# A change to a kernel

A Trainium2 kernel in raw Bass. Each change is traced through the code before it is run; then its result is given, and at the end why.

## The inputs

From the reference program:

~~~python
kernel_name = 'mk_cond_resid_d2_seqx_r8_7426c0'
~~~

The reference program's inputs, by name, type and shape:

~~~text
x: float32 [64, 32, 512]
itok_B_0_7: int32 [64]
itok_B_4_50: int32 [64]
L0_cond_W: float32 [512, 512]
L0_cond_Wr: float32 [8, 512]
L0_cond_A: float32 [8, 16, 512]
L0_cond_B: float32 [8, 512, 16]
L1_cond_A: float32 [64, 512, 16]
L1_cond_B: float32 [64, 16, 512]
~~~

## The kernel

This version passes the check below. Parts that the changes do not touch are left out, as marked.

~~~python
from contextlib import ExitStack
import concourse.bass as bass
from concourse import mybir
P = 128
F32 = mybir.dt.float32
F32R = mybir.dt.float32r
BF16 = mybir.dt.bfloat16
I32 = mybir.dt.int32
U32 = mybir.dt.uint32
ALU = mybir.AluOpType
ACT = mybir.ActivationFunctionType
LANG_BIAS = 5.0
SCALING0 = 32.0 / 16.0
WARM = 6
def two_block_kernel(nc, x, id_table, w, aw, b0, a1, b1, out, *, tokens_per_batch,
                     experts, rank, adapters):
    _, NB, K, TB = x.shape
    D = K * P
    AWN = aw.shape[2]
    H = experts * rank
    TILES = TB // P
    BPG = P // rank
    GT = BPG * tokens_per_batch
    GPB = TB // GT
    NG = NB * GPB
    CW = 32
    CT = P // CW
    BPT = CW // rank
    NT = BPT * tokens_per_batch
    assert H == P and GPB == 2 and K == 4 and TILES == 4 and TILES // 2 * AWN <= 512
    SLOTS = 2 * GPB
    with ExitStack() as ctx:
        def sb(name, shape, dt=F32):
            return ctx.enter_context(nc.sbuf_tensor(name, shape, dt))
        def psum(name):
            return ctx.enter_context(nc.psum_tensor(name, [P, 512], F32))
        def sem(name):
            return ctx.enter_context(nc.semaphore(name))
        xs = sb("xs", [P, NB, K, TB])
        x_hi, x_lo = sb("x_hi", [P, 2, K, TB], F32R), sb("x_lo", [P, 2, K, TB], F32R)
        ws = sb("ws", [P, K, K, P])
        w_hi, w_lo = sb("w_hi", [P, K, K, P], F32R), sb("w_lo", [P, K, K, P], F32R)
        aws = sb("aws", [P, K, AWN])
        b0s = sb("b0s", [P, D])
        b0_hi, b0_lo = sb("b0_hi", [P, D], F32R), sb("b0_lo", [P, D], F32R)
        rows = sb("rows", [P, SLOTS, D])
        b1s = sb("b1s", [P, NG, BPG * rank, K])
        a1_ops = sb("a1_ops", [P, SLOTS, 2, D], F32R)
        a1_hi, a1_rest = sb("a1_hi", [P, GPB, D], F32R), sb("a1_rest", [P, GPB, D])
        logits = sb("logits", [P, TILES, experts])
        top = sb("top", [P, TILES, 8])
        top_at = sb("top_at", [P, TILES, 8], U32)
# ... lines 53 to 58 left out
        picked_w = sb("picked_w", [P, TILES, 2, experts])
        gate = sb("gate", [P, TILES, experts])
        gated = sb("gated", [P, TILES, H])
        gt_hi, gt_lo = sb("gt_hi", [P, TB], F32R), sb("gt_lo", [P, TB], F32R)
        down = sb("down", [P, GPB, GT])
        down_ops = sb("down_ops", [P, SLOTS, 2, GT], F32R)
        zeros = sb("zeros", [P, 512], BF16)
# ... lines 66 to 68 left out
        own_in_half = sb("own_in_half", [P, BPG // 2])
        expert_no = sb("expert_no", [P, experts])
        part_no = sb("part_no", [P, 1], I32)
        rank_no = sb("rank_no", [P, 1], I32)
        IDS = NG + NG * BPG
        ids = sb("ids", [P, IDS + NB * TILES], I32)
        adapter_ids, language_ids = ids[:, 0:IDS], ids[:, IDS:]
        wrap = sb("wrap", [P, IDS], I32)
        wrapped = sb("wrapped", [P, IDS], I32)
        clamped = sb("clamped", [P, IDS], I32)
        row_base = sb("row_base", [P, NG], I32)
        row_at = sb("row_at", [P, NG], I32)
        is_language = sb("is_language", [P, NB, TILES, experts])
        main = [psum(f"main{i}") for i in range(4)]
        aw_ps = [psum(f"aw_ps{i}") for i in range(2)]
        side = [psum(f"side{i}") for i in range(2)]
        ids_loaded = sem("ids_loaded")
        x0_loaded = [sem(f"x0_loaded{c}") for c in range(K)]
        x_loaded = [None] + [sem(f"x_loaded{t}") for t in range(1, NB)]
        w_loaded = [sem(f"w_loaded{c}") for c in range(K)]
        aw_loaded = [sem("aw_loaded0"), sem("aw_loaded_rest")]
# ... lines 90 to 93 left out
        const_step, const_ready = sem("const_step"), sem("const_ready")
        x_lo_ready, a1_lo_ready, w_lo_ready = sem("x_lo_ready"), sem("a1_lo_ready"), sem("w_lo_ready")
        w_hi_ready, b0_hi_ready = sem("w_hi_ready"), sem("b0_hi_ready")
        x_hi_ready, a1_hi_ready, a1_packed = sem("x_hi_ready"), sem("a1_hi_ready"), sem("a1_packed")
        gt_hi_ready, down_hi_ready = sem("gt_hi_ready"), sem("down_hi_ready")
# ... lines 99 to 102 left out
        gt_lo_ready = sem("gt_lo_ready")
        down_ready, down_lo_ready = sem("down_ready"), sem("down_lo_ready")
        pads_ready = sem("pads_ready")
        gap_ready, gated_ready = sem("gap_ready"), sem("gated_ready")
        x2_ready, row_at_ready, clamped_ready = sem("x2_ready"), sem("row_at_ready"), sem("clamped_ready")
        vector_step, index_step = sem("vector_step"), sem("index_step")
        rank_ready = sem("rank_ready")
        aw_done, base_done, lora_done = sem("aw_done"), sem("base_done"), sem("lora_done")
        gt_done, down_done, up_done = sem("gt_done"), sem("down_done"), sem("up_done")
        PARTS = K * GPB
        up_banks = main[2:] + side[:1] + aw_ps + side[:1] + aw_ps
        EARLY = 5
        last_banks = main + side + aw_ps
        last_x1_banks = [main[K - 1], aw_ps[0]]
        halves = [slice(0, P // 2), slice(P // 2, P)]
        def packed(g):
            return g // GPB < NB - 1
        def h_parts(u):
            if u == 0:
                banks, n = [side[1], side[0]] + aw_ps, 1
            else:
                banks, n = aw_ps, TILES // 2
            return [(slice(i * n, (i + 1) * n), bank[:, 0:n * AWN].rearrange("p (j n) -> p j n", j=n))
                    for i, bank in enumerate(banks)]
        block = ctx.enter_context(nc.Block())
        @block.sync
        def _(sp):
            for c in range(K):
                sp.dma_start(xs[:, 0, c, :], x[:, 0, c, :]).then_inc(x0_loaded[c], 16)
            sp.dma_start(ws[:, 0], w[:, 0]).then_inc(w_loaded[0], 16)
            sp.wait_ge(x0_loaded[1], 16)
            sp.dma_start(ws[:, 1], w[:, 1]).then_inc(w_loaded[1], 16)
            sp.dma_start(ids[:], id_table).then_inc(ids_loaded, 16)
            sp.wait_ge(x0_loaded[2], 16)
            sp.dma_start(ws[:, 2], w[:, 2]).then_inc(w_loaded[2], 16)
            sp.dma_start(b0s[:], b0).then_inc(b0_loaded, 16)
            sp.wait_ge(x0_loaded[3], 16)
            sp.dma_start(ws[:, 3], w[:, 3]).then_inc(w_loaded[3], 16)
            sp.dma_start(xs[:, 1], x[:, 1]).then_inc(x_loaded[1], 16)
            def load_b1(g):
                _, ids = nc.values_load_multi_w_load_instructions(
                    clamped[0:1, NG + g * BPG:NG + (g + 1) * BPG], engines=[mybir.EngineType.SP], min_val=0,
                    max_val=adapters - 1, skip_runtime_bounds_check_because="GpSimd clamped them")
                for b, adapter in enumerate(ids):
                    sp.dma_start(b1s[:, g, b * rank:(b + 1) * rank],
                                 b1[bass.ds(adapter, 1)].rearrange("a p (r k) -> p (a r) k", k=K))\
                      .then_inc(b1_loaded[g], 16)
            sp.wait_ge(clamped_ready, 1)
            for t in range(NB):
                for g in range(t * GPB, (t + 1) * GPB):
                    load_b1(g)
                if t + 2 < NB:
                    sp.dma_start(xs[:, t + 2], x[:, t + 2]).then_inc(x_loaded[t + 2], 16)
            for t in range(NB - 1):
                for c in range(K):
                    sp.wait_ge(x2_ready, t * PARTS + (c + 1) * GPB)
                    sp.dma_start(out[:, t, c, :], xs[:, t, c, :]).then_inc(stored, 16)
            for s in range(GPB):
                n = slice(s * GT, (s + 1) * GT)
                for c in range(2, K + 1, 2):
                    sp.wait_ge(x2_ready, (NB - 1) * PARTS + s * K + c)
                    sp.dma_start(out[:, NB - 1, c - 2:c, n], xs[:, NB - 1, c - 2:c, n]).then_inc(stored, 16)
            sp.wait_ge(stored, 16 * (K * (NB - 1) + GPB * K // 2))
        @block.gpsimd
        def _(pool):
# ... lines 168 to 238 left out
        def _(act):
# ... lines 240 to 243 left out
            def round_hi(dst, src, ready):
                nc.scalar.activation(dst, src, ACT.Copy).then_inc(ready, 1)
# ... lines 246 to 248 left out
            def x_half(t, c):
                if t == 0:
                    act.wait_ge(x0_loaded[c], 16)
                elif c == 0:
                    act.wait_ge(x_loaded[t], 16)
                    if t >= 2:
                        act.wait_ge(base_done, (t - 1) * K)
                round_hi(x_hi[:, t % 2, c], xs[:, t, c], x_hi_ready)
            def a1_half(g):
                act.wait_ge(rows_loaded[g], 16)
                if g >= SLOTS:
                    act.wait_ge(up_done, PARTS * (g // GPB - 1))
                s = g % SLOTS
                if packed(g):
                    if g >= GPB:
                        act.wait_ge(a1_lo_ready, g - GPB + 1)
                    round_hi(a1_hi[:, g % GPB], rows[:, s], a1_hi_ready)
                else:
                    round_hi(a1_ops[:, s, 0], rows[:, s], a1_hi_ready)
            def pack_a1(g):
                act.wait_ge(a1_lo_ready, g + 1)
                s = g % SLOTS
                for h, own in enumerate(halves):
                    nc.scalar.activation(a1_ops[own, s, h], a1_hi[own, g % GPB], ACT.Copy)
                    last = nc.scalar.activation(a1_ops[halves[1 - h], s, h], a1_rest[own, g % GPB], ACT.Copy)
                last.then_inc(a1_packed, 1)
            def exp_gap(u):
                act.wait_ge(gap_ready, u + 1)
                nc.scalar.activation(gap_exp[:], gap[:], ACT.Exp).then_inc(exp_ready, 1)
            def gt_half(u):
                act.wait_ge(gt_done, u + 1)
                if u >= 1:
                    act.wait_ge(lora_done, u * K)
                round_hi(gt_hi[:], side[1][:], gt_hi_ready)
            def down_half(g):
                act.wait_ge(down_ready, g + 1)
                if g >= SLOTS:
                    act.wait_ge(up_done, PARTS * (g // GPB - 1))
                s = g % SLOTS
                if packed(g):
                    for to in (0, 1):
                        for h, own in enumerate(halves):
                            last = nc.scalar.activation(down_ops[halves[h ^ to], s, h, 0:GT // 2],
                                                        down[own, g % GPB, 0:GT // 2], ACT.Copy)
                        last.then_inc(down_hi_ready, 1)
                else:
                    round_hi(down_ops[:, s, 0], down[:, g % GPB], down_hi_ready)
# ... lines 296 to 299 left out
            exp_gap(0)
            act.wait_ge(b0_loaded, 16)
            round_hi(b0_hi[:], b0s[:], b0_hi_ready)
            for c in range(K):
                x_half(1, c)
            gt_half(0)
            for t in range(NB - 1):
                if t == 0:
                    for g in range(GPB):
                        a1_half(g)
                    for g in range(GPB):
                        pack_a1(g)
                exp_gap(t + 1)
                for g in range(t * GPB, (t + 1) * GPB):
                    down_half(g)
                gt_half(t + 1)
                for g in range((t + 1) * GPB, (t + 2) * GPB):
                    a1_half(g)
                if t + 2 < NB:
                    for c in range(K):
                        x_half(t + 2, c)
                    for g in range((t + 1) * GPB, (t + 2) * GPB):
# ... lines 322 to 325 left out
        def _(dve):
            steps = [0]
            def then_wait(instruction):
                steps[0] += 1
                instruction.then_inc(vector_step, 1)
                dve.wait_ge(vector_step, steps[0])
            def split_lo(dst, src, hi, ready):
                nc.vector.tensor_tensor(dst, src, hi.bitcast(F32), ALU.subtract).then_inc(ready, 1)
            def top_two(u):
                dve.wait_ge(aw_done, u + 1)
                for j, h in h_parts(u):
                    last = nc.vector.scalar_tensor_tensor(logits[:, j], is_language[:, u, j], LANG_BIAS,
                                                          h[:, :, H:AWN], ALU.mult, ALU.add)
                then_wait(last)
                for j in range(TILES):
                    last = nc.vector.max(top[:, j], logits[:, j])
                then_wait(last)
                nc.vector.tensor_tensor(gap[:], top[:, :, 1], top[:, :, 0], ALU.subtract).then_inc(gap_ready, 1)
            def pick():
                for j in range(TILES):
                    last = nc.vector.max_index(top_at[:, j], top[:, j], logits[:, j])
                then_wait(last)
                then_wait(nc.vector.tensor_tensor(
                    picked[:], top_at[:, :, 0:2].unsqueeze(3).broadcast_to([P, TILES, 2, experts]),
                    expert_no[:].unsqueeze(1).unsqueeze(1).broadcast_to([P, TILES, 2, experts]), ALU.is_equal))
            def gate_h(u):
                dve.wait_ge(exp_ready, u + 1)
                then_wait(nc.vector.tensor_scalar(denom[:], gap_exp[:], 1.0, None, ALU.add))
                then_wait(nc.vector.reciprocal(inv[:], denom[:]))
                nc.vector.tensor_scalar(weight[:, :, 0], inv[:], SCALING0, None, ALU.mult)
                then_wait(nc.vector.scalar_tensor_tensor(weight[:, :, 1], gap_exp[:], SCALING0, inv[:],
                                                         ALU.mult, ALU.mult))
                then_wait(nc.vector.tensor_tensor(
                    picked_w[:], picked[:], weight[:].unsqueeze(3).broadcast_to([P, TILES, 2, experts]), ALU.mult))
                then_wait(nc.vector.tensor_tensor(gate[:], picked_w[:, :, 0], picked_w[:, :, 1], ALU.add))
                if u >= 1:
                    dve.wait_ge(gt_done, u)
                for j, h in h_parts(u):
                    last = nc.vector.tensor_tensor(
                        gated[:, j].rearrange("p j (e r) -> p j e r", e=experts),
                        h[:, :, 0:H].rearrange("p j (e r) -> p j e r", e=experts),
                        gate[:, j].unsqueeze(3).broadcast_to([P, j.stop - j.start, experts, rank]), ALU.mult)
                    if j.stop in (TILES // 2, TILES):
                        last.then_inc(gated_ready, 1)
            def add_x1(t, c):
                dve.wait_ge(lora_done, t * K + c + 1)
                nc.vector.tensor_tensor(xs[:, t, c], main[c][:], xs[:, t, c], ALU.add).then_inc(x1_ready, 1)
            def add_x1_last(s):
                n = slice(s * GT, (s + 1) * GT)
                dve.wait_ge(lora_done, NB * K + s)
                nc.vector.tensor_tensor(xs[:, NB - 1, K - 1, n], last_x1_banks[s][:, 0:GT], xs[:, NB - 1, K - 1, n],
                                        ALU.add).then_inc(x1_ready, 1)
            def mask_down(g):
                dve.wait_ge(down_done, g + 1)
                tiles, own = (CT // 2, own_in_half) if packed(g) else (CT, own_batch)
                spread = [P, tiles, BPT, tokens_per_batch]
                nc.vector.tensor_tensor(
                    down[:, g % GPB, 0:tiles * NT].rearrange("p (j b n) -> p j b n", j=tiles, b=BPT),
                    side[g % 2][:, 0:NT].rearrange("p (b n) -> p b n", b=BPT).unsqueeze(1).broadcast_to(spread),
                    own[:].rearrange("p (j b) -> p j b", j=tiles).unsqueeze(3).broadcast_to(spread),
                    ALU.mult).then_inc(down_ready, 1)
            def down_rest(g):
                s = g % SLOTS
                if packed(g):
                    dve.wait_ge(down_hi_ready, 2 * g + 1)
                    for h, own in enumerate(halves):
                        last = nc.vector.tensor_tensor(
                            down_ops[own, s, h, GT // 2:], down[own, g % GPB, 0:GT // 2],
                            down_ops[own, s, h, 0:GT // 2].bitcast(F32), ALU.subtract)
                    last.then_inc(down_lo_ready, 1)
                else:
                    dve.wait_ge(down_hi_ready, NG - GPB + g + 1)
                    split_lo(down_ops[:, s, 1], down[:, g % GPB], down_ops[:, s, 0], down_lo_ready)
            def gt_rest(u):
                dve.wait_ge(gt_hi_ready, u + 1)
                split_lo(gt_lo[:], side[1][:], gt_hi[:], gt_lo_ready)
            def add_x2_last(s, c):
                n = slice(s * GT, (s + 1) * GT)
                dve.wait_ge(up_done, (NB - 1) * PARTS + s * K + c + 1)
                nc.vector.tensor_tensor(xs[:, NB - 1, c, n], last_banks[s * K + c][:, 0:GT], xs[:, NB - 1, c, n],
                                        ALU.add).then_inc(x2_ready, 1)
            def add_x2(t, parts):
                def one(i, part):
                    c, s = divmod(i, GPB)
                    to = xs[:, t, c, s * GT:(s + 1) * GT].rearrange("p (h n) -> p h n", h=2)
                    return nc.vector.tensor_tensor(
                        to, up_banks[i][:].rearrange("p (h q n) -> p h q n", h=2, q=2)[:, :, part], to, ALU.add)
                for i in parts:
                    dve.wait_ge(up_done, t * PARTS + i + 1)
                    last = one(i, 0)
                then_wait(last)
                for i in parts:
                    one(i, 1).then_inc(x2_ready, 1)
            def w_rest(c):
                dve.wait_ge(w_hi_ready, c)
                split_lo(w_lo[:, c], ws[:, c], w_hi[:, c], w_lo_ready)
            nc.vector.memset(zeros[:], 0.0).then_inc(zeros_ready, 1)
            for h in range(2):
                nc.vector.memset(down_ops[halves[1 - h], :, h, GT // 2:].bitcast(F32), 0.0).then_inc(pads_ready, 1)
            dve.wait_ge(const_ready, 1)
            nc.vector.tensor_scalar(rank_no[:], part_no[:], rank - 1, None, ALU.bitwise_and).then_inc(rank_ready, 1)
            dve.wait_ge(const_ready, 4)
            nc.vector.tensor_tensor(own_in_half[:], own_batch[:, 0:BPG // 2], own_batch[:, BPG // 2:],
                                    ALU.add).then_inc(vector_step, 1)
            steps[0] += 1
            def x0_rest(c):
                dve.wait_ge(x_hi_ready, c + 1)
                split_lo(x_lo[:, 0, c], xs[:, 0, c], x_hi[:, 0, c], x0_lo_ready)
            x0_rest(0)
            x0_rest(1)
            dve.wait_ge(w_loaded[0], 16)
            nc.vector.tensor_copy(w_hi[:, 0], ws[:, 0]).then_inc(w0_hi_ready, 1)
            dve.wait_ge(w0_hi_ready, 1)
            split_lo(w_lo[:, 0], ws[:, 0], w_hi[:, 0], w0_lo_ready)
            x0_rest(2)
            x0_rest(3)
            dve.wait_ge(ids_loaded, 16)
            then_wait(nc.vector.tensor_tensor(
                is_language[:].rearrange("p t j e -> p (t j) e"),
                language_ids.unsqueeze(2).broadcast_to([P, NB * TILES, experts]),
                expert_no[:].unsqueeze(1).broadcast_to([P, NB * TILES, experts]), ALU.is_equal))
            w_rest(1)
            top_two(0)
            pick()
            w_rest(2)
            w_rest(3)
            gate_h(0)
            dve.wait_ge(b0_hi_ready, 1)
            split_lo(b0_lo[:], b0s[:], b0_hi[:], b0_lo_ready)
            gt_rest(0)
            for t in range(NB):
                more = t + 1 < NB
                for c in range(K):
                    if c == 2 and t >= 1:
                        add_x2(t - 1, range(EARLY, PARTS))
                    if c == (K - 1 if t else 1) and more:
                        top_two(t + 1)
                    if more or c < K - 1:
                        add_x1(t, c)
                if more:
                    pick()
                    for g in range(t * GPB, (t + 1) * GPB):
                        mask_down(g)
                    gate_h(t + 1)
                    for g in range(t * GPB, (t + 1) * GPB):
                        down_rest(g)
                    gt_rest(t + 1)
                    for i in range(0, EARLY, 2):
                        add_x2(t, range(i, min(i + 2, EARLY)))
            add_x1_last(0)
            mask_down(NG - 2)
# ... lines 477 to 484 left out
        def _(pe):
            def base(t, c):
                if c == 0:
                    pe.wait_ge(w0_hi_ready, 1)
                else:
                    pe.wait_ge(w_hi_ready, c)
                if t >= 1:
                    if c < 2:
                        pe.wait_ge(x1_ready, (t - 1) * K + c + 1)
                    else:
                        pe.wait_ge(x2_ready, (t - 1) * PARTS + c - 1)
                base_products(t, c, main[c][:], slice(0, TB))
# ... lines 497 to 515 left out
            def lora(t, c):
                if c == 0:
                    pe.wait_ge(gt_hi_ready, t + 1)
                    pe.wait_ge(b0_hi_ready, 1)
                    pe.wait_ge(b0_lo_ready, 1)
                    pe.wait_ge(gt_lo_ready, t + 1)
                lora_products(c, main[c][:], slice(0, TB))
            def lora_products(c, out_ap, n):
                m = slice(c * P, (c + 1) * P)
                nc.tensor.matmul(out_ap, b0_hi[:, m], gt_hi[:, n], start=False, stop=False)
                nc.tensor.matmul(out_ap, b0_lo[:, m], gt_hi[:, n], start=False, stop=False)
                nc.tensor.matmul(out_ap, b0_hi[:, m], gt_lo[:, n], start=False, stop=True).then_inc(lora_done, 1)
            def base_last(s):
                pe.wait_ge(x2_ready, (NB - 2) * PARTS + (K - 2 if s == 0 else PARTS - 1))
                base_products(NB - 1, K - 1, last_x1_banks[s][:, 0:GT], slice(s * GT, (s + 1) * GT))
            def lora_last(s):
                lora_products(K - 1, last_x1_banks[s][:, 0:GT], slice(s * GT, (s + 1) * GT))
            def aw_product(u, j, k):
                h = [h[:, j - js.start] for js, h in h_parts(u) if js.start <= j < js.stop][0]
                return nc.tensor.matmul(h, xs[:, u, k, j * P:(j + 1) * P], aws[:, k], start=(k == 0), stop=(k == K - 1))
            def aw_first():
                for k in range(K):
                    if k <= 1:
                        pe.wait_ge(aw_loaded[k], 16)
                    pe.wait_ge(x0_loaded[k], 16)
                    for j in range(TILES):
                        last = aw_product(0, j, k)
                last.then_inc(aw_done, 1)
            def aw_tiles(u):
                pe.wait_ge(x_loaded[u], 16)
                pe.wait_ge(gated_ready, u * 2)
                if u >= 2:
                    pe.wait_ge(x2_ready, (u - 1) * PARTS)
                for j in range(TILES):
                    for k in range(K):
                        last = aw_product(u, j, k)
                last.then_inc(aw_done, 1)
            def gt_transposes(u):
                pe.wait_ge(gated_ready, u * 2 + 1)
                if u == 0:
                    pe.wait_ge(const_ready, 3)
                else:
                    pe.wait_ge(down_ready, u * GPB)
                for j in range(TILES):
                    if j == TILES // 2:
                        pe.wait_ge(gated_ready, u * 2 + 2)
                    last = nc.tensor.transpose(side[1][:, j * P:(j + 1) * P], gated[:, j], ident[:])
                last.then_inc(gt_done, 1)
            def down_part(g, k):
                t, s = g // GPB, g % GPB
                if t == NB - 1 and k == K - 1:
                    pe.wait_ge(x1_ready, NB * K + s)
                else:
                    pe.wait_ge(x1_ready, t * K + k + 1)
                if k == 0:
                    pe.wait_ge(b1_loaded[g], 16 * BPG)
                    if s == 1:
                        pe.wait_ge(gt_lo_ready, t + 1)
                    elif t >= 1:
                        pe.wait_ge(x2_ready, t * PARTS)
                for j in range(CT):
                    n = s * GT + j * NT
                    last = nc.tensor.matmul(side[s][j * CW:(j + 1) * CW, 0:NT], b1s[:, g, j * CW:(j + 1) * CW, k],
                                            xs[:, t, k, n:n + NT], start=(k == 0), stop=(k == K - 1),
                                            tile_position=(0, j * CW))
                if k == K - 1:
                    last.then_inc(down_done, 1)
            def up(t, i):
                bank = up_banks[i]
                c, s = divmod(i, GPB)
                g, a = t * GPB + s, (t * GPB + s) % SLOTS
                if i < GPB:
                    pe.wait_ge(a1_packed, g + 1)
                    pe.wait_ge(down_hi_ready, 2 * g + 2)
                    pe.wait_ge(down_lo_ready, g + 1)
                    pe.wait_ge(pads_ready, 2)
                if bank in main:
                    pe.wait_ge(x1_ready, t * K + main.index(bank) + 1)
                if i >= EARLY:
                    pe.wait_ge(x2_ready, t * PARTS + up_banks.index(bank) + 1)
                for h in range(2):
                    last = nc.tensor.matmul(bank[:, h * GT:(h + 1) * GT], a1_ops[:, a, h, c * P:(c + 1) * P],
                                            down_ops[:, a, h], start=True, stop=True)
                last.then_inc(up_done, 1)
            def up_last(s, c):
                g, a, m = NG - GPB + s, (NG - GPB + s) % SLOTS, slice(c * P, (c + 1) * P)
# ... lines 602 to 615 left out
            base(0, 0)
            base(0, 1)
            base(0, 2)
            gt_transposes(0)
            base(0, 3)
            for c in range(K):
                if c == 1:
                    aw_tiles(1)
                lora(0, c)
            for t in range(NB - 1):
                for k in range(K - 1):
                    down_part(t * GPB, k)
                    down_part(t * GPB + 1, k)
                down_part(t * GPB, K - 1)
                down_part(t * GPB + 1, K - 1)
                base(t + 1, 0)
                gt_transposes(t + 1)
                base(t + 1, 1)
                for i in range(EARLY):
                    up(t, i)
# ... lines 636 to 640 left out
                lora(t + 1, 2)
                if t + 2 < NB:
                    base(t + 1, 3)
                    aw_tiles(t + 2)
                    lora(t + 1, 3)
            base_last(0)
            lora_last(0)
# ... lines 648 to 656 left out
def kernel(x, itok_B_0_7, itok_B_4_50, L0_cond_W, L0_cond_Wr, L0_cond_A, L0_cond_B, L1_cond_A, L1_cond_B):
# ... lines 658 to 662 left out
    adapter, language = np.asarray(itok_B_4_50), np.asarray(itok_B_0_7)
    B, T, D = x.shape
    E, R, _ = a0.shape
    NA = a1.shape[0]
    K, TB = D // P, 512
    NB = B * T // TB
    arrays = {
        "x_t": x.reshape(NB, TB, K, P).transpose(3, 0, 2, 1),
        "id_table": np.concatenate([np.repeat(adapter.reshape(-1, P // R).T, R, axis=0),
                                    np.broadcast_to(adapter.reshape(1, B), (P, B)),
                                    np.repeat(language.reshape(-1, P // T).T, T, axis=0)], axis=1),
        "w_t": w.reshape(K, P, K, P).transpose(3, 0, 2, 1),
        "aw_t": np.concatenate([a0.reshape(E * R, D), wr]).T.reshape(K, P, -1).transpose(1, 0, 2),
        "b0_t": b0.transpose(0, 2, 1).reshape(E * R, D),
# ... lines 677 to 681 left out
    aps = [nc.dram_tensor(k, v.shape, mybir.dt.from_np(v.dtype), kind="ExternalInput").ap() for k, v in arrays.items()]
    out = nc.dram_tensor("out_t", arrays["x_t"].shape, F32, kind="ExternalOutput").ap()
# ... lines 684 to 687 left out
~~~

## The check

Each version is built for the chip and then run in the instruction-level simulator with its race detector on. The run must end, and the outputs must be finite and agree with the reference within bounds. A version can fail by a data race, a semaphore race, a deadlock, NaN or inf, wrong values, a read of memory that it has not written, or a refusal by the build. The simulator fills memory that was never written with NaN and refuses most reads of bytes that still belong to an earlier tile. The race detector takes semaphore waits and drains, with what follows from them, as order. Queue order serves between TensorE's matmuls and transposes, except in the row-tile case below; on another engine it does not order a compute instruction's write after an earlier compute instruction's read, whatever the distance. It also counts as data races, when nothing orders them, two engines on one PSUM bank and 32-partition quadrant, reads included; two matmuls from different row tiles of one tiling mode into one bank and quadrant; and two Pool instructions in which different Q7 cores both read or both write the same 16 partitions, the cores being counted from each operand's start partition. A wait on an engine's compute instruction covers its earlier compute instructions. Most reads of SBUF or PSUM bytes last written under another tensor's name are refused, padding included.

## Change 1, to the kernel above

~~~diff
--- before.py
+++ after.py
@@ -41,6 +41,7 @@
         ws = sb("ws", [P, K, K, P])
         w_hi, w_lo = sb("w_hi", [P, K, K, P], F32R), sb("w_lo", [P, K, K, P], F32R)
         aws = sb("aws", [P, K, AWN])
+        aw_hi, aw_lo = sb("aw_hi", [P, K, H], F32R), sb("aw_lo", [P, K, H], F32R)
         b0s = sb("b0s", [P, D])
         b0_hi, b0_lo = sb("b0_hi", [P, D], F32R), sb("b0_lo", [P, D], F32R)
         rows = sb("rows", [P, SLOTS, D])
@@ -59,6 +60,11 @@
         picked_w = sb("picked_w", [P, TILES, 2, experts])
         gate = sb("gate", [P, TILES, experts])
         gated = sb("gated", [P, TILES, H])
+        logits_t = sb("logits_t", [P, TILES, CW])
+        logits_b = sb("logits_b", [P, TILES, CW])
+        gate_t = sb("gate_t", [P, NB - 1, CW])
+        gate_rows = sb("gate_rows", [P, NB - 1, TB])
+        gate_dram = nc.dram_tensor("gate_rows_t", (NB - 1, experts, TB), F32, kind="Internal").ap()
         gt_hi, gt_lo = sb("gt_hi", [P, TB], F32R), sb("gt_lo", [P, TB], F32R)
         down = sb("down", [P, GPB, GT])
         down_ops = sb("down_ops", [P, SLOTS, 2, GT], F32R)
@@ -69,16 +75,20 @@
         own_in_half = sb("own_in_half", [P, BPG // 2])
         expert_no = sb("expert_no", [P, experts])
         part_no = sb("part_no", [P, 1], I32)
+        quadrant_no = sb("quadrant_no", [P, 1], I32)
         rank_no = sb("rank_no", [P, 1], I32)
         IDS = NG + NG * BPG
         ids = sb("ids", [P, IDS + NB * TILES], I32)
-        adapter_ids, language_ids = ids[:, 0:IDS], ids[:, IDS:]
+        adapter_ids, language_ids = ids[:, 0:IDS], ids[:, IDS:IDS + TILES]
+        block_language = ids[:, IDS + TILES:]
         wrap = sb("wrap", [P, IDS], I32)
         wrapped = sb("wrapped", [P, IDS], I32)
         clamped = sb("clamped", [P, IDS], I32)
         row_base = sb("row_base", [P, NG], I32)
         row_at = sb("row_at", [P, NG], I32)
-        is_language = sb("is_language", [P, NB, TILES, experts])
+        is_language = sb("is_language", [P, TILES, experts])
+        row_expert = sb("row_expert", [P, 1])
+        is_block_language = sb("is_block_language", [P, NB - 1, TILES])
         main = [psum(f"main{i}") for i in range(4)]
         aw_ps = [psum(f"aw_ps{i}") for i in range(2)]
         side = [psum(f"side{i}") for i in range(2)]
@@ -104,26 +114,27 @@
         down_ready, down_lo_ready = sem("down_ready"), sem("down_lo_ready")
         pads_ready = sem("pads_ready")
         gap_ready, gated_ready = sem("gap_ready"), sem("gated_ready")
+        aw_hi_ready, aw_lo_ready = sem("aw_hi_ready"), sem("aw_lo_ready")
+        logits_done, logits_taken = sem("logits_done"), sem("logits_taken")
+        h_done, gated_t_ready, gate_t_ready = sem("h_done"), sem("gated_t_ready"), sem("gate_t_ready")
+        gate_written = sem("gate_written")
+        gate_spread = [None] + [sem(f"gate_spread{u}") for u in range(1, NB)]
         x2_ready, row_at_ready, clamped_ready = sem("x2_ready"), sem("row_at_ready"), sem("clamped_ready")
         vector_step, index_step = sem("vector_step"), sem("index_step")
         rank_ready = sem("rank_ready")
         aw_done, base_done, lora_done = sem("aw_done"), sem("base_done"), sem("lora_done")
         gt_done, down_done, up_done = sem("gt_done"), sem("down_done"), sem("up_done")
         PARTS = K * GPB
-        up_banks = main[2:] + side[:1] + aw_ps + side[:1] + aw_ps
+        h_bank, logits_bank = aw_ps
+        up_banks = main[2:] + side + [logits_bank, h_bank] + side
         EARLY = 5
         last_banks = main + side + aw_ps
         last_x1_banks = [main[K - 1], aw_ps[0]]
         halves = [slice(0, P // 2), slice(P // 2, P)]
         def packed(g):
             return g // GPB < NB - 1
-        def h_parts(u):
-            if u == 0:
-                banks, n = [side[1], side[0]] + aw_ps, 1
-            else:
-                banks, n = aw_ps, TILES // 2
-            return [(slice(i * n, (i + 1) * n), bank[:, 0:n * AWN].rearrange("p (j n) -> p j n", j=n))
-                    for i, bank in enumerate(banks)]
+        def h_parts():
+            return [(j, bank[:, 0:AWN]) for j, bank in enumerate([side[1], side[0]] + aw_ps)]
         block = ctx.enter_context(nc.Block())
         @block.sync
         def _(sp):
@@ -147,16 +158,35 @@
                     sp.dma_start(b1s[:, g, b * rank:(b + 1) * rank],
                                  b1[bass.ds(adapter, 1)].rearrange("a p (r k) -> p (a r) k", k=K))\
                       .then_inc(b1_loaded[g], 16)
-            sp.wait_ge(clamped_ready, 1)
-            for t in range(NB):
-                for g in range(t * GPB, (t + 1) * GPB):
-                    load_b1(g)
-                if t + 2 < NB:
-                    sp.dma_start(xs[:, t + 2], x[:, t + 2]).then_inc(x_loaded[t + 2], 16)
-            for t in range(NB - 1):
+            def spread_gates(u):
+                sp.wait_ge(gate_t_ready, u)
+                sp.dma_start(gate_dram[u - 1].rearrange("e (q i) -> q e i", i=CW), gate_t[:, u - 1])\
+                  .then_inc(gate_written, 16)
+                sp.wait_ge(gate_written, 16 * u)
+                sp.dma_start(gate_rows[:, u - 1], gate_dram[u - 1].unsqueeze(1).broadcast_to([experts, rank, TB]))\
+                  .then_inc(gate_spread[u], 16)
+            def store(t):
                 for c in range(K):
                     sp.wait_ge(x2_ready, t * PARTS + (c + 1) * GPB)
                     sp.dma_start(out[:, t, c, :], xs[:, t, c, :]).then_inc(stored, 16)
+            sp.wait_ge(clamped_ready, 1)
+            load_b1(0)
+            sp.dma_start(xs[:, 2], x[:, 2]).then_inc(x_loaded[2], 16)
+            load_b1(1)
+            spread_gates(1)
+            sp.wait_ge(down_done, GPB)
+            load_b1(2)
+            load_b1(3)
+            sp.dma_start(xs[:, 3], x[:, 3]).then_inc(x_loaded[3], 16)
+            spread_gates(2)
+            load_b1(4)
+            load_b1(5)
+            store(0)
+            spread_gates(3)
+            load_b1(6)
+            load_b1(7)
+            store(1)
+            store(2)
             for s in range(GPB):
                 n = slice(s * GT, (s + 1) * GT)
                 for c in range(2, K + 1, 2):
@@ -276,10 +306,13 @@
                 act.wait_ge(gap_ready, u + 1)
                 nc.scalar.activation(gap_exp[:], gap[:], ACT.Exp).then_inc(exp_ready, 1)
             def gt_half(u):
-                act.wait_ge(gt_done, u + 1)
-                if u >= 1:
+                if u == 0:
+                    act.wait_ge(gt_done, 1)
+                    round_hi(gt_hi[:], side[1][:], gt_hi_ready)
+                else:
+                    act.wait_ge(gated_t_ready, u)
                     act.wait_ge(lora_done, u * K)
-                round_hi(gt_hi[:], side[1][:], gt_hi_ready)
+                    round_hi(gt_hi[:], h_bank[:], gt_hi_ready)
             def down_half(g):
                 act.wait_ge(down_ready, g + 1)
                 if g >= SLOTS:
@@ -300,21 +333,25 @@
             exp_gap(0)
             act.wait_ge(b0_loaded, 16)
             round_hi(b0_hi[:], b0s[:], b0_hi_ready)
+            act.wait_ge(aw_loaded[0], 16)
+            act.wait_ge(aw_loaded[1], 16)
+            round_hi(aw_hi[:], aws[:, :, 0:H], aw_hi_ready)
             for c in range(K):
                 x_half(1, c)
             gt_half(0)
+            exp_gap(1)
+            for g in range(GPB):
+                a1_half(g)
+            for g in range(GPB):
+                pack_a1(g)
             for t in range(NB - 1):
-                if t == 0:
-                    for g in range(GPB):
-                        a1_half(g)
-                    for g in range(GPB):
-                        pack_a1(g)
-                exp_gap(t + 1)
                 for g in range(t * GPB, (t + 1) * GPB):
                     down_half(g)
-                gt_half(t + 1)
+                if t + 2 < NB:
+                    exp_gap(t + 2)
                 for g in range((t + 1) * GPB, (t + 2) * GPB):
                     a1_half(g)
+                gt_half(t + 1)
                 if t + 2 < NB:
                     for c in range(K):
                         x_half(t + 2, c)
@@ -331,24 +368,37 @@
                 dve.wait_ge(vector_step, steps[0])
             def split_lo(dst, src, hi, ready):
                 nc.vector.tensor_tensor(dst, src, hi.bitcast(F32), ALU.subtract).then_inc(ready, 1)
-            def top_two(u):
-                dve.wait_ge(aw_done, u + 1)
-                for j, h in h_parts(u):
-                    last = nc.vector.scalar_tensor_tensor(logits[:, j], is_language[:, u, j], LANG_BIAS,
-                                                          h[:, :, H:AWN], ALU.mult, ALU.add)
-                then_wait(last)
+            def top_two(logit):
                 for j in range(TILES):
-                    last = nc.vector.max(top[:, j], logits[:, j])
+                    last = nc.vector.max(top[:, j], logit(j))
                 then_wait(last)
                 nc.vector.tensor_tensor(gap[:], top[:, :, 1], top[:, :, 0], ALU.subtract).then_inc(gap_ready, 1)
-            def pick():
+            def token_logits():
+                dve.wait_ge(aw_done, 1)
+                for j, h in h_parts():
+                    last = nc.vector.scalar_tensor_tensor(logits[:, j], is_language[:, j], LANG_BIAS, h[:, H:AWN],
+                                                          ALU.mult, ALU.add)
+                then_wait(last)
+            def block_logits(u):
+                dve.wait_ge(logits_done, u)
+                nc.vector.scalar_tensor_tensor(
+                    logits_t[:], is_block_language[:, u - 1].unsqueeze(2).broadcast_to([P, TILES, CW]), LANG_BIAS,
+                    logits_bank[:, 0:P].rearrange("p (b i) -> p b i", b=TILES), ALU.mult, ALU.add)\
+                    .then_inc(logits_taken, 1)
+                dve.wait_ge(logits_taken, u)
+                then_wait(nc.vector.transpose(logits_b[:], logits_t[:]))
+            def logit_0(j):
+                return logits[:, j]
+            def logit_b(b):
+                return logits_b[:, b, CW - experts:CW]
+            def pick(logit):
                 for j in range(TILES):
-                    last = nc.vector.max_index(top_at[:, j], top[:, j], logits[:, j])
+                    last = nc.vector.max_index(top_at[:, j], top[:, j], logit(j))
                 then_wait(last)
                 then_wait(nc.vector.tensor_tensor(
                     picked[:], top_at[:, :, 0:2].unsqueeze(3).broadcast_to([P, TILES, 2, experts]),
                     expert_no[:].unsqueeze(1).unsqueeze(1).broadcast_to([P, TILES, 2, experts]), ALU.is_equal))
-            def gate_h(u):
+            def gates(u):
                 dve.wait_ge(exp_ready, u + 1)
                 then_wait(nc.vector.tensor_scalar(denom[:], gap_exp[:], 1.0, None, ALU.add))
                 then_wait(nc.vector.reciprocal(inv[:], denom[:]))
@@ -359,14 +409,20 @@
                     picked_w[:], picked[:], weight[:].unsqueeze(3).broadcast_to([P, TILES, 2, experts]), ALU.mult))
                 then_wait(nc.vector.tensor_tensor(gate[:], picked_w[:, :, 0], picked_w[:, :, 1], ALU.add))
                 if u >= 1:
-                    dve.wait_ge(gt_done, u)
-                for j, h in h_parts(u):
+                    nc.vector.transpose(gate_t[:, u - 1], gate[:].rearrange("p b e -> p (b e)")).then_inc(
+                        gate_t_ready, 1)
+            def gate_h():
+                for j, h in h_parts():
                     last = nc.vector.tensor_tensor(
-                        gated[:, j].rearrange("p j (e r) -> p j e r", e=experts),
-                        h[:, :, 0:H].rearrange("p j (e r) -> p j e r", e=experts),
-                        gate[:, j].unsqueeze(3).broadcast_to([P, j.stop - j.start, experts, rank]), ALU.mult)
-                    if j.stop in (TILES // 2, TILES):
+                        gated[:, j].rearrange("p (e r) -> p e r", e=experts),
+                        h[:, 0:H].rearrange("p (e r) -> p e r", e=experts),
+                        gate[:, j].unsqueeze(2).broadcast_to([P, experts, rank]), ALU.mult)
+                    if j + 1 in (TILES // 2, TILES):
                         last.then_inc(gated_ready, 1)
+            def gate_h_t(u):
+                dve.wait_ge(h_done, u)
+                dve.wait_ge(gate_spread[u], 16)
+                nc.vector.tensor_tensor(h_bank[:], h_bank[:], gate_rows[:, u - 1], ALU.mult).then_inc(gated_t_ready, 1)
             def add_x1(t, c):
                 dve.wait_ge(lora_done, t * K + c + 1)
                 nc.vector.tensor_tensor(xs[:, t, c], main[c][:], xs[:, t, c], ALU.add).then_inc(x1_ready, 1)
@@ -398,7 +454,9 @@
                     split_lo(down_ops[:, s, 1], down[:, g % GPB], down_ops[:, s, 0], down_lo_ready)
             def gt_rest(u):
                 dve.wait_ge(gt_hi_ready, u + 1)
-                split_lo(gt_lo[:], side[1][:], gt_hi[:], gt_lo_ready)
+                if u >= 1:
+                    dve.wait_ge(lora_done, u * K)
+                split_lo(gt_lo[:], (h_bank if u else side[1])[:], gt_hi[:], gt_lo_ready)
             def add_x2_last(s, c):
                 n = slice(s * GT, (s + 1) * GT)
                 dve.wait_ge(up_done, (NB - 1) * PARTS + s * K + c + 1)
@@ -424,6 +482,10 @@
                 nc.vector.memset(down_ops[halves[1 - h], :, h, GT // 2:].bitcast(F32), 0.0).then_inc(pads_ready, 1)
             dve.wait_ge(const_ready, 1)
             nc.vector.tensor_scalar(rank_no[:], part_no[:], rank - 1, None, ALU.bitwise_and).then_inc(rank_ready, 1)
+            nc.vector.tensor_scalar(quadrant_no[:], part_no[:], CW - 1, None, ALU.bitwise_and).then_inc(vector_step, 1)
+            steps[0] += 1
+            dve.wait_ge(vector_step, steps[0])
+            then_wait(nc.vector.tensor_scalar(row_expert[:], quadrant_no[:], float(experts - CW), None, ALU.add))
             dve.wait_ge(const_ready, 4)
             nc.vector.tensor_tensor(own_in_half[:], own_batch[:, 0:BPG // 2], own_batch[:, BPG // 2:],
                                     ALU.add).then_inc(vector_step, 1)
@@ -440,36 +502,51 @@
             x0_rest(2)
             x0_rest(3)
             dve.wait_ge(ids_loaded, 16)
+            nc.vector.tensor_tensor(
+                is_block_language[:].rearrange("p u b -> p (u b)"), block_language,
+                row_expert[:].broadcast_to([P, (NB - 1) * TILES]), ALU.is_equal).then_inc(vector_step, 1)
+            steps[0] += 1
             then_wait(nc.vector.tensor_tensor(
-                is_language[:].rearrange("p t j e -> p (t j) e"),
-                language_ids.unsqueeze(2).broadcast_to([P, NB * TILES, experts]),
-                expert_no[:].unsqueeze(1).broadcast_to([P, NB * TILES, experts]), ALU.is_equal))
+                is_language[:], language_ids.unsqueeze(2).broadcast_to([P, TILES, experts]),
+                expert_no[:].unsqueeze(1).broadcast_to([P, TILES, experts]), ALU.is_equal))
             w_rest(1)
-            top_two(0)
-            pick()
+            token_logits()
+            top_two(logit_0)
+            pick(logit_0)
             w_rest(2)
             w_rest(3)
-            gate_h(0)
+            gates(0)
+            gate_h()
             dve.wait_ge(b0_hi_ready, 1)
             split_lo(b0_lo[:], b0s[:], b0_hi[:], b0_lo_ready)
+            dve.wait_ge(aw_hi_ready, 1)
+            split_lo(aw_lo[:], aws[:, :, 0:H], aw_hi[:], aw_lo_ready)
+            block_logits(1)
+            top_two(logit_b)
             gt_rest(0)
+            pick(logit_b)
             for t in range(NB):
                 more = t + 1 < NB
                 for c in range(K):
                     if c == 2 and t >= 1:
                         add_x2(t - 1, range(EARLY, PARTS))
-                    if c == (K - 1 if t else 1) and more:
-                        top_two(t + 1)
                     if more or c < K - 1:
                         add_x1(t, c)
                 if more:
-                    pick()
                     for g in range(t * GPB, (t + 1) * GPB):
                         mask_down(g)
-                    gate_h(t + 1)
+                    if t == 0:
+                        gates(1)
+                    if t + 2 < NB:
+                        block_logits(t + 2)
+                        top_two(logit_b)
+                        pick(logit_b)
                     for g in range(t * GPB, (t + 1) * GPB):
                         down_rest(g)
+                    gate_h_t(t + 1)
                     gt_rest(t + 1)
+                    if t + 2 < NB:
+                        gates(t + 2)
                     for i in range(0, EARLY, 2):
                         add_x2(t, range(i, min(i + 2, EARLY)))
             add_x1_last(0)
@@ -526,39 +603,54 @@
                 nc.tensor.matmul(out_ap, b0_lo[:, m], gt_hi[:, n], start=False, stop=False)
                 nc.tensor.matmul(out_ap, b0_hi[:, m], gt_lo[:, n], start=False, stop=True).then_inc(lora_done, 1)
             def base_last(s):
-                pe.wait_ge(x2_ready, (NB - 2) * PARTS + (K - 2 if s == 0 else PARTS - 1))
+                pe.wait_ge(x2_ready, (NB - 2) * PARTS + up_banks.index(last_x1_banks[s]) + 1)
                 base_products(NB - 1, K - 1, last_x1_banks[s][:, 0:GT], slice(s * GT, (s + 1) * GT))
             def lora_last(s):
                 lora_products(K - 1, last_x1_banks[s][:, 0:GT], slice(s * GT, (s + 1) * GT))
-            def aw_product(u, j, k):
-                h = [h[:, j - js.start] for js, h in h_parts(u) if js.start <= j < js.stop][0]
-                return nc.tensor.matmul(h, xs[:, u, k, j * P:(j + 1) * P], aws[:, k], start=(k == 0), stop=(k == K - 1))
             def aw_first():
                 for k in range(K):
                     if k <= 1:
                         pe.wait_ge(aw_loaded[k], 16)
                     pe.wait_ge(x0_loaded[k], 16)
+                    for j, h in h_parts():
+                        last = nc.tensor.matmul(h, xs[:, 0, k, j * P:(j + 1) * P], aws[:, k], start=(k == 0),
+                                                stop=(k == K - 1))
+                last.then_inc(aw_done, 1)
+            def logits_product(u):
+                pe.wait_ge(x_loaded[u], 16)
+                if u == 1:
+                    pe.wait_ge(gated_ready, 2)
+                elif u == 2:
+                    pe.wait_ge(logits_taken, 1)
+                else:
+                    pe.wait_ge(x2_ready, (u - 3) * PARTS + up_banks.index(logits_bank) + 1)
+                for k in range(K):
                     for j in range(TILES):
-                        last = aw_product(0, j, k)
-                last.then_inc(aw_done, 1)
-            def aw_tiles(u):
-                pe.wait_ge(x_loaded[u], 16)
-                pe.wait_ge(gated_ready, u * 2)
-                if u >= 2:
-                    pe.wait_ge(x2_ready, (u - 1) * PARTS)
-                for j in range(TILES):
-                    for k in range(K):
-                        last = aw_product(u, j, k)
-                last.then_inc(aw_done, 1)
-            def gt_transposes(u):
-                pe.wait_ge(gated_ready, u * 2 + 1)
-                if u == 0:
-                    pe.wait_ge(const_ready, 3)
-                else:
-                    pe.wait_ge(down_ready, u * GPB)
+                        last = nc.tensor.matmul(logits_bank[j * CW:(j + 1) * CW, 0:P], aws[:, k, AWN - CW:AWN],
+                                                xs[:, u, k, j * P:(j + 1) * P], start=(k == 0), stop=(k == K - 1),
+                                                tile_position=(0, j * CW))
+                last.then_inc(logits_done, 1)
+            def h_product(u):
+                s = u % 2
+                pe.wait_ge(aw_hi_ready, 1)
+                pe.wait_ge(aw_lo_ready, 1)
+                if u == 1:
+                    pe.wait_ge(gated_ready, 2)
+                else:
+                    pe.wait_ge(x2_ready, (u - 2) * PARTS + up_banks.index(h_bank) + 1)
+                for k in range(K):
+                    nc.tensor.matmul(h_bank[:], aw_hi[:, k], x_hi[:, s, k], start=(k == 0), stop=False)
+                for k in range(K):
+                    nc.tensor.matmul(h_bank[:], aw_lo[:, k], x_hi[:, s, k], start=False, stop=False)
+                for k in range(K):
+                    last = nc.tensor.matmul(h_bank[:], aw_hi[:, k], x_lo[:, s, k], start=False, stop=(k == K - 1))
+                last.then_inc(h_done, 1)
+            def gt_transposes():
+                pe.wait_ge(gated_ready, 1)
+                pe.wait_ge(const_ready, 3)
                 for j in range(TILES):
                     if j == TILES // 2:
-                        pe.wait_ge(gated_ready, u * 2 + 2)
+                        pe.wait_ge(gated_ready, 2)
                     last = nc.tensor.transpose(side[1][:, j * P:(j + 1) * P], gated[:, j], ident[:])
                 last.then_inc(gt_done, 1)
             def down_part(g, k):
@@ -569,10 +661,10 @@
                     pe.wait_ge(x1_ready, t * K + k + 1)
                 if k == 0:
                     pe.wait_ge(b1_loaded[g], 16 * BPG)
-                    if s == 1:
-                        pe.wait_ge(gt_lo_ready, t + 1)
-                    elif t >= 1:
+                    if t >= 1:
                         pe.wait_ge(x2_ready, t * PARTS)
+                    elif s == 1:
+                        pe.wait_ge(gt_lo_ready, 1)
                 for j in range(CT):
                     n = s * GT + j * NT
                     last = nc.tensor.matmul(side[s][j * CW:(j + 1) * CW, 0:NT], b1s[:, g, j * CW:(j + 1) * CW, k],
@@ -591,7 +683,11 @@
                     pe.wait_ge(pads_ready, 2)
                 if bank in main:
                     pe.wait_ge(x1_ready, t * K + main.index(bank) + 1)
-                if i >= EARLY:
+                if bank is logits_bank:
+                    pe.wait_ge(logits_taken, min(t + 2, NB - 1))
+                if bank is h_bank:
+                    pe.wait_ge(gt_lo_ready, t + 2)
+                if up_banks.index(bank) < i:
                     pe.wait_ge(x2_ready, t * PARTS + up_banks.index(bank) + 1)
                 for h in range(2):
                     last = nc.tensor.matmul(bank[:, h * GT:(h + 1) * GT], a1_ops[:, a, h, c * P:(c + 1) * P],
@@ -616,11 +712,10 @@
             base(0, 0)
             base(0, 1)
             base(0, 2)
-            gt_transposes(0)
+            logits_product(1)
+            gt_transposes()
             base(0, 3)
             for c in range(K):
-                if c == 1:
-                    aw_tiles(1)
                 lora(0, c)
             for t in range(NB - 1):
                 for k in range(K - 1):
@@ -628,8 +723,10 @@
                     down_part(t * GPB + 1, k)
                 down_part(t * GPB, K - 1)
                 down_part(t * GPB + 1, K - 1)
+                if t + 2 < NB:
+                    logits_product(t + 2)
                 base(t + 1, 0)
-                gt_transposes(t + 1)
+                h_product(t + 1)
                 base(t + 1, 1)
                 for i in range(EARLY):
                     up(t, i)
@@ -641,7 +738,6 @@
                 lora(t + 1, 2)
                 if t + 2 < NB:
                     base(t + 1, 3)
-                    aw_tiles(t + 2)
                     lora(t + 1, 3)
             base_last(0)
             lora_last(0)
@@ -670,7 +766,9 @@
         "x_t": x.reshape(NB, TB, K, P).transpose(3, 0, 2, 1),
         "id_table": np.concatenate([np.repeat(adapter.reshape(-1, P // R).T, R, axis=0),
                                     np.broadcast_to(adapter.reshape(1, B), (P, B)),
-                                    np.repeat(language.reshape(-1, P // T).T, T, axis=0)], axis=1),
+                                    np.repeat(language[:TB // T].reshape(-1, P // T).T, T, axis=0),
+                                    np.repeat(language.reshape(NB, TB // P, P // T).transpose(1, 0, 2)[:, 1:], T, axis=0)
+                                    .reshape(P, -1)], axis=1),
         "w_t": w.reshape(K, P, K, P).transpose(3, 0, 2, 1),
         "aw_t": np.concatenate([a0.reshape(E * R, D), wr]).T.reshape(K, P, -1).transpose(1, 0, 2),
         "b0_t": b0.transpose(0, 2, 1).reshape(E * R, D),
~~~

### Trace

1. Hunks, in order.
- New SBUF `aw_hi`, `aw_lo` (F32R), `logits_t`, `logits_b`, `gate_t`, `gate_rows`, `quadrant_no`, `row_expert`, `is_block_language`; new DRAM `gate_dram`; `ids` split into `language_ids` and `block_language`.
- New semaphores; `h_bank, logits_bank = aw_ps`; `up_banks` = main2, main3, side0, side1, logits_bank, h_bank, side0, side1; `h_parts()` for block 0 only.
- SP: `spread_gates`, `store`, a hand-ordered schedule for NB = 4.
- ACT: `gt_half` reads `h_bank`; `aw_hi` rounding; loop reordered.
- DVE: `block_logits`, `gates`, `gate_h_t`, two transposes, new constants, new order.
- PE: `logits_product`, `h_product`, new waits in `base_last`, `down_part`, `up`.
- Host: new `id_table` tail.

2. Sizes. `load_b1(7)` gives NG = 8, NB = 4, PARTS = 8, GT = 256. `gate_t` rows hold CW = 32 = TILES·experts, so experts = 8, rank = 16, AWN = 136, BPG = 8, 32 tokens per batch. The id tail is 4 + 12 = NB·TILES columns, matching `ids`.

3. Space, KiB per partition. Before: xs 32, x_hi/x_lo 32, ws and halves 24, aws 2.1, b0 6, rows 8, b1s 16, a1_ops 16, a1_hi/rest 8, gated 2, gt 4, down 2, down_ops 8, zeros 1: about 161 plus small tensors. Growth: 4 + 1 + 0.4 + 6, about 11.5. The total stays far below 208.

4. Logit layout. `logits_product` puts aw columns 104..135 on partitions 32j..32j+31, with tokens of tile j in columns 0:128. Experts sit on rows 24..31, and `row_expert` = p%32 − 24 matches. The four groups use different quadrants, so each `start` clears only its own bits. `block_language` has, on quadrant j, column (u, b) = language[u, j, b], after `transpose(1, 0, 2)[:, 1:]` and a repeat by T = 32. Block b of 32 tokens is batch b of tile j, which agrees. After the 32×32 transpose, partition 32j+i of block b is token 128j+32b+i, and columns 24:32 are experts.

5. Gate layout. The transpose of `gate` gives `gate_t[32j + 8b + e, i]`. The destination `"e (q i) -> q e i"` has q of 16; partition = 8q + e gives q = 4j + b and token 32q + i = 128j + 32b + i. The second DMA gives partition 16e + r the row of expert e, which matches `h_bank` rows (e, r). The two sides of both DMAs have different shapes, in the first [16, 8, 32] against [128, 32]; what the builder does with that is not settled by the printed lines. `sp.wait_ge(gate_written, 16 * u)` orders the read after the write, with one write in flight at a time.

6. Shared gate buffers on DVE. The order is top_two(1), pick, …, `gates(1)`, block_logits(2), top_two, pick, `gates(2)`, then at t = 1 block_logits(3), top_two, pick, `gates(3)`. Each rewrite of `gap` follows `dve.wait_ge(exp_ready, u + 1)` of the previous `gates`. Does `exp_gap(u+1)` overwrite `gap_exp` under DVE reads? It waits on `gap_ready`, raised by a DVE instruction after those reads. Does `gates(u+1)` overwrite `gate` under the transpose of `gates(u)`? Its earlier `then_wait` calls cover that transpose. `logits_t` and `logits_b` are likewise covered by `then_wait` in `block_logits`, `top_two` and `pick`.

7. `logits_bank`. Product 1 waits `gated_ready` 2, after the last `gate_h` read. Product 2 waits `logits_taken` 1. `up(0,4)` waits `logits_taken` 2. Product 3 waits `x2_ready` 0 + 4 + 1 = 5, the final read of part 4. `up(1,4)` waits `logits_taken` 3. `up(2,4)` waits only min(4,3) = 3; are the reads of part 4 at t = 1 (x2 count 13) covered? `down_part` at t = 2, k = 0 waits `x2_ready` 16 earlier on PE, which closes it.

8. `h_bank`. `h_product(1)` waits `gated_ready` 2; (2) waits `x2_ready` 6; (3) waits 14. `gate_h_t` waits `h_done`, ACT waits `gated_t_ready`, `gt_rest` waits `gt_hi_ready`, `up(t,5)` waits `gt_lo_ready` t+2. No two engines share the bank. `base_last(1)` waits 16 + 5 + 1 = 22, the last read of part 5; `base_last(0)` waits 18 for main3.

9. `x_hi`/`x_lo` readiness for `h_product(u)`. It has no wait of its own and follows `base(u, 0)`, whose waits are in `base_products`, left out. Does `x_half(u+2)` overwrite the slot under it? It waits `base_done` (u+1)·K, raised by `base(u, 3)`, issued after `h_product(u)`; a wait on a PE instruction covers earlier ones.

10. Side banks. `up(t,3)` writes side1 with no side wait, but `up(t,0..1)` waited on `down_lo_ready`, raised after both `mask_down`. `up(t,6)`, `up(t,7)` wait `x2_ready` t·8+3 and +4. `down_part` at t ≥ 1 waits t·8 for both s. At t = 0 side0's reads by `gate_h` are covered by `gated_ready` 2 in `logits_product(1)`.

11. Removed wait. `aw_tiles(u)` formerly read raw `xs[:, u]` before `add_x1` overwrote it. `logits_product(u)` precedes `lora(u, ·)` on PE, and `add_x1` waits `lora_done`. `round_hi(aw_hi…)` waits both `aw_loaded`; `aw_lo` waits `aw_hi_ready`.

12. Deadlock, start and t = 0. DVE `block_logits(1)` needs product 1, which needs `x_loaded[1]` and `gate_h`, both earlier. `gt_rest(0)` needs ACT `gt_half(0)`, which needs `gt_transposes`. ACT `exp_gap(1)` follows `top_two`. SP issues `load_b1(0)`, x2, `load_b1(1)` before blocking in `spread_gates(1)`, so downs, masks and `gates(1)` proceed. PE product 2 needs x2, already issued. ACT then runs `down_half(0,1)`, `exp_gap(2)`, `a1_half(2,3)` with no `up_done` wait, and `gt_half(1)`. DVE runs `down_rest`, `gate_h_t(1)`, `gt_rest(1)`, `gates(2)`. PE `base(1,0)` needs `x_half(1)`, which is early. SP issues b1 2, 3 and x3 before `spread_gates(2)`.

13. t = 1. `a1_half(4)` waits `up_done` 8, issued by PE before `lora(1,2)` (lines 636 to 640 left out; DVE's `add_x2(0, 5..7)` before `add_x1(1,2)` implies that position). ACT ran `x_half(2)` at the end of t = 0, after `gt_half(1)`, so `base(2,0)` and `h_product(2)` are fed. `pack_a1(2,3)` needs `split_a1` and the Pool gathers, left out. SP `store(0)` needs x2 up to 8, reached before mask_down(2); `spread_gates(3)` needs `gates(3)`, which needs `gate_spread[2]` only. `load_b1(4,5)` precede it, `load_b1(6,7)` follow and are needed only after the loop.

14. t = 2. ACT `x_half(3)` at the end of t = 1 waits `base_done` 8, long met. `a1_half(6)` waits `up_done` 16, from t = 1. `gate_h_t(3)` needs `spread_gates(3)`, which SP reaches without later dependence. No cycle appears in the printed lines.

15. Operands. The in-place `tensor_tensor(h_bank, h_bank, gate_rows)` takes one PSUM input and writes fp32, as the Trainium skill page "PSUM — Partial Sum Buffer" allows. `row_expert` is F32 from an I32 input by add, exact at these values. All rows of `logits_t` are written by the product, so the transpose reads nothing unwritten. The h product drops only lo·lo, as `lora_products` does, and routing logits stay fp32.

16. Weighing. No fault is certain from the printed lines. The riskiest new access is the reuse of `h_bank` among PE, DVE and ACT, closed by `pe.wait_ge(gt_lo_ready, t + 2)` and the `x2_ready` wait in `h_product`. Open points are the `x_lo` waits inside `base_products` and the builder's handling of the two gate DMAs. The forecast is a pass.

Verdict before the run: it passes the check (chance of passing: 66 in 100).

### Result

The version failed with a data race.

~~~text
RaceCondition: Single-core race (core 0)
WRITE(a1_hi) without proper synchronization with prior op READ(a1_hi) which is Activation instruction #22, but this WRITE is only synchronized with Activation instructions through #21.
Prior Instruction I-721 : ACT Activation wait:S[a1_lo_ready]>=1 out=[dt.float32r@a1_ops_set:[[4096, 64], [1, 512]]] in=[dt.float32r@a1_hi_set:[[1024, 64], [1, 512]], 0, 1, 0] func=ActivationFunctionType.Copy 
Current Instruction I-744 : ACT Activation wait:S[a1_lo_ready]>=1 out=[dt.float32r@a1_hi_set:[[1024, 128], [1, 512]]] in=[dt.float32@rows_set+1024:[[2048, 128], [1, 512]], 0, 1, 0] func=ActivationFunctionType.Copy  update:S[a1_hi_ready]++1
~~~

## Trying a fix

The WRITE is I-744, `a1_half(2)`: input `rows+1024` is slot 2, output `a1_hi[:, 0]`. The READ is I-721, ACT #22, the first copy of `pack_a1(0)`. The write is ordered only through #21, since `a1_lo_ready` speaks for roundings, not for pack reads. Before the change, `gt_half(1)` and its `gt_done` wait stood ahead: that count followed `gate_h(1)`, hence `exp_gap(1)`, which ACT ran after both packs. The reordered ACT loop runs `exp_gap(1)` before the packs and `gt_half(1)` after `a1_half(2)`, so no intervening wait covers them. A repair must order each packed rounding after `pack_a1(g - GPB)`. Its last copy raises `a1_packed` to g - GPB + 1. Waiting for that inside `a1_half` serves g = 2 to 5 and keeps the new order.

~~~diff
--- before.py
+++ after.py
@@ -292,4 +292,5 @@
                 if packed(g):
                     if g >= GPB:
+                        act.wait_ge(a1_packed, g - GPB + 1)
                         act.wait_ge(a1_lo_ready, g - GPB + 1)
                     round_hi(a1_hi[:, g % GPB], rows[:, s], a1_hi_ready)
~~~

`a1_packed` of 1 covers all four copies of `pack_a1(0)`, #22 included; counts 2, 3 and 4 do the same for g = 3, 4 and 5. Each awaited pack already stands earlier on ACT, so the wait adds no cycle. No space or new semaphore is used. The remaining risk is a second fault that this one hid, such as the `x_lo` waits in left-out lines or the two gate DMAs; a pass is the likelier result. Chance of passing: 77 in 100.

The patched version passed the check.

The run confirms that the added wait orders the rewrite of `a1_hi`, and that no second fault stops the check; the patched version was not run on a chip. The patch cures the reported race and keeps the whole change. It asks only that a packed rounding start after its slot's earlier pack has finished. "Each awaited pack already stands earlier on ACT" rests, for g = 4 and 5, on left-out lines.

## Why change 1 failed

The check's rule decides: off TensorE, queue order does not order a write after an earlier read. Before the change, the chain `exp_ready` 2, `gated_ready`, `gt_done` 2 led back to ScalarE and protected the rewrite.

Likely only the checker objects: the Trainium skill page "PSUM — Partial Sum Buffer" calls the ScalarE queue strict FIFO, and 16 activations lie between the pair.

The trace in hindsight. Step 12 wrote down the faulty order, "ACT then runs `down_half(0,1)`, `exp_gap(2)`, `a1_half(2,3)` with no `up_done` wait, and `gt_half(1)`", but tested it only for deadlock. No step checked the reuse of `a1_hi`; step 3 only counted its size. Step 1 noted "loop reordered", and step 11 examined a removed wait, but not the ordering lost by moving ScalarE calls. Step 16 then named `h_bank` as the riskiest access and found no certain fault in the printed lines.

The printed code showed the gap. `a1_half` reuses `a1_hi[:, g % GPB]` under `act.wait_ge(a1_lo_ready, g - GPB + 1)`, the same count that the earlier pack of that slot waits on before it reads, so that wait cannot cover the pack's reads. Asking what else covered them leads to the `gt_done` wait in `gt_half`, which the diff moved behind `a1_half` and replaced. The patched version waits for the pack itself.

Step 13 also overstated that `gates(3)` "needs `gate_spread[2]` only": it waits on `exp_ready` 4 and follows the `h_done` and `gt_hi_ready` waits. In step 15, `logits_t` is written by the `scalar_tensor_tensor`, not by the product.

To carry over. When calls on an engine other than TensorE are reordered in raw Bass, list each buffer that the engine both reads and later rewrites, and find the wait that covers the read. If it was a round trip through other engines, check that both ends still lie between the read and the write.
